# A change to a kernel

A Trainium2 kernel in raw Bass. Each change is traced through the code before it is run; then its result is given, and at the end why.

## The inputs

From the reference program:

~~~python
kernel_name = 'mk_seq_postln_d2_jaxref_r4_0bd434'
~~~

The reference program's inputs, by name, type and shape:

~~~text
L0_attn_x: float32 [2, 2048, 256]
L0_attn_W_in: float32 [1024, 256]
L0_attn_W_conv: float32 [512, 1, 4]
L0_attn_W_xproj: float32 [48, 512]
L0_attn_W_dt: float32 [512, 16]
L0_attn_b_dt: float32 [512]
L0_attn_A_log: float32 [512, 16]
L0_attn_D: float32 [512]
L0_attn_W_out: float32 [256, 512]
L0_ffn_W_in: float32 [2040, 256]
L0_ffn_b_in: float32 [2040]
L0_ffn_W_out: float32 [256, 2040]
L1_attn_Wq: float32 [256, 1024]
L1_attn_Wk: float32 [256, 256]
L1_attn_Wv: float32 [256, 256]
L1_attn_Wo: float32 [1024, 256]
L1_ffn_gate_w: float32 [64, 256]
L1_ffn_w_gate: float32 [64, 192, 256]
L1_ffn_w_up: float32 [64, 192, 256]
L1_ffn_w_down: float32 [64, 256, 192]
~~~

## The kernel

This version passes the check below. Parts that the changes do not touch are left out, as marked.

~~~python
# ... lines 1 to 4 stand in the diff
ACT = mybir.ActivationFunctionType
F32 = mybir.dt.float32
F32R = mybir.dt.float32r
P = 128
BATCH, LENGTH, DM = 2, 2048, 256
TOKENS = BATCH * LENGTH
KD = DM // P
class Tally:
    def __init__(self, sem, per=1, ahead=0):
        self.sem, self.per, self.ahead = sem, per, ahead
    def credit(self, eng):
        eng.sem_inc(self.sem, self.ahead * self.per)
    def at(self, rnd, k=None):
        return (rnd + self.ahead) * self.per + (self.per if k is None else k)
def mamba(nc, x_T, W_inT, conv_w, W_xprojT, W_dtT, b_dt, A_log, D_skip, sel_bc, ident, y_scr):
    DI, NST, RANK, TAPS = 512, 16, 16, 4
    DB = DI // P
    TC = 512
    CHUNKS = TOKENS // TC
    PER_SEQ = LENGTH // TC
    NBC = RANK + 2 * NST
    LOW = 64
# ... lines 27 to 39 stand in the diff
            return ctx.enter_context(nc.sbuf_tensor(name, shape, dt))
        def pb(name, shape):
            return ctx.enter_context(nc.psum_tensor(name, shape, F32))
        def tally(name, per=1, ahead=0):
            sems.append(nc.alloc_semaphore(name))
            return Tally(sems[-1], per, ahead)
        w_in = sb("w_in", [P, KD, 2 * DI])
        w_xp = sb("w_xp", [P, DB, PARTS])
        w_dt = sb("w_dt", [RANK, DI])
        taps = sb("taps", [P, DB, TAPS])
        dt_bias = sb("dt_bias", [P, DB])
        a_log = sb("a_log", [P, DB, NST])
        neg_a = sb("neg_a", [P, DB, NST])
        d_skip = sb("d_skip", [P, DB])
        sel = sb("sel", [PARTS, 2 * NST, P], F32R)
        idn = sb("idn1", [P, P])
        skip = sb("skip", [P, DB, P])
        xt = sb("xt", [P, 2, KD, TC])
# ... lines 58 to 79 stand in the diff
        xt_ld = [tally("xt_ld0", 16), tally("xt_ld1", 16)]
        sel_ready = tally("sel_ready")
# ... lines 82 to 111 stand in the diff
            def load(sem, *pairs):
                for dst, src in pairs:
                    with nc.allow_non_contiguous_dma(reason="small vectors, once"):
                        sp_eng.dma_start(dst, src).then_inc(sem, 16)
            load(front_ld.sem,
                 (w_in[:, :, :], W_inT.rearrange("(k p) n -> p k n", p=P)),
                 (taps[:, :, :], conv_w.rearrange("(d p) t -> p d t", p=P)))
            load(xt_ld[0].sem, (xt[:, 0, :, :], xT_view[:, :, 0:TC]))
            load(consts.sem,
# ... lines 121 to 123 left out
                 (w_dt[:, :], W_dtT),
                 (dt_bias[:, :], b_dt.rearrange("(d p) -> p d", p=P)),
                 (d_skip[:, :], D_skip.rearrange("(d p) -> p d", p=P)),
                 (idn[:, :], ident),
                 (sel_in[:, 0:NST, :], sel_bc[:, 0:NST, :]),
                 (sel_in[:, NST:, :], sel_bc[:, NST:, :]))
# ... lines 130 to 380 stand in the diff
                if t > 1:
                    pool.wait_ge(conv_step.sem, conv_step.at(k - 1, j * (TAPS - 1) + t - 1))
                nc.gpsimd.tensor_tensor(xc[:, k % 2, j, :], xc[:, k % 2, j, :], tapped[:, j % 2, t - 1, :],
                                        ALU.add).then_inc(conv_step.sem, 1)
            def halo(k):
                pool.wait_ge(tap_done.sem, tap_done.at(k))
                pool.sem_inc(pool_seen.sem)
                if (k + 1) % PER_SEQ:
                    ins = nc.gpsimd.tensor_copy(xraw[:, :, 0:TAPS - 1], xraw[:, :, TC:])
                else:
                    ins = nc.gpsimd.memset(xraw[:, :, 0:TAPS - 1], 0.0)
                ins.then_inc(halo_done.sem, 1)
            pool.wait_ge(consts.sem, 16 * CONSTS)
# ... lines 394 to 427 stand in the diff
                            ins = nc.vector.scalar_tensor_tensor(xc[:, 0, j, :], xraw[:, j, t:t + TC], taps[:, j, t:t + 1],
                                                                 xc[:, 0, j, :], ALU.mult, ALU.add)
                        ins.then_inc(tap_done.sem, 1)
            def low_parts(k):
# ... lines 432 to 491 stand in the diff
NT = TOKENS // P
def tree_ffn(nc, y_scr, x_rows, W_outT, F_inT, F_bias, F_outT, ident, x2_rows, x2_T):
    DI, PAR, DEPTH = 512, 8, 7
    NODES = 2 ** (DEPTH + 1) - 1
    WIDTH = PAR * NODES
    DB = DI // P
    LB = 4
    LC = WIDTH // LB
    NB = -(-WIDTH // P)
    TAIL = WIDTH - (NB - 1) * P
# ... lines 502 to 506 left out
    with ExitStack() as ctx:
        def sb(name, shape, dt=F32):
            return ctx.enter_context(nc.sbuf_tensor(name, shape, dt))
        def pb(name, shape):
            return ctx.enter_context(nc.psum_tensor(name, shape, F32))
        def tally(name, per=1, ahead=0):
            sems.append(nc.alloc_semaphore(name))
            return Tally(sems[-1], per, ahead)
# ... lines 515 to 518 left out
        idn = sb("idn2", [P, P])
# ... lines 520 to 536 left out
        ps_l = pb("ps_l", [P, LB, 512])
        ps_o = pb("ps_o", [P, 512])
        ps_d = pb("ps_d", [P, 512])
        ps_t = pb("ps_t", [P, 2, 4, P])
# ... lines 541 to 574 left out
        def _(sp):
# ... lines 576 to 578 left out
            load(0, slice(0, P))
            for dst, src, ready in (
                (w_out[:, :, :], W_outT.rearrange("(d p) n -> p d n", p=P), front_ld),
                (idn[:, :], ident, front_ld),
                (f_in[:, :, :], F_inT.rearrange("(k p) n -> p k n", p=P), consts),
                (f_bias[:, :], F_bias.rearrange("(o n) -> o n", o=1).to_broadcast((P, WIDTH)), consts),
            ):
                sp.dma_start(dst, src).then_inc(ready.sem, 16)
            load(1, slice(P, 2 * P))
# ... lines 588 to 595 left out
            load(0, slice(2 * P, 3 * P))
            with sp.Fori(0, NT // 2) as i:
                ahead = [sp.snap(((2 * i + s + 3) % NT) * P) for s in range(2)]
                here = [sp.snap((2 * i + s) * P) for s in range(2)]
                prev = [sp.snap(((2 * i + s + NT - 1) % NT) * P) for s in range(2)]
                for s in range(2):
# ... lines 602 to 605 left out
                    sp.dma_start(x2T_view[:, :, bass.ds(prev[s], P)], x2T[:, 1 - s, :, :]).then_inc(x2T_out[1 - s].sem, 16)
# ... lines 607 to 618 left out
        def _(pe):
# ... lines 620 to 625 left out
            def turn(t, use, blocks):
                pe.wait_ge(tr_ev.sem, tr_ev.at(t, use - 1))
                for b, (rows, src) in enumerate(blocks):
                    last = nc.tensor.transpose(ps_t[0:rows, use % 2, b, :], src, idn[:, :])
# ... lines 630 to 641 left out
            def nodes_out(t, s):
                pe.wait_ge(masked.sem, masked.at(t))
                flat = acts[:, s, :, :].rearrange("p a n -> p (a n)")
                for g in range(TG + 1):
                    if g < TG:
                        blocks = [(min(P, WIDTH - b * P), flat[:, b * P:min((b + 1) * P, WIDTH)]) for b in range(4 * g, 4 * g + 4)]
                        turn(t, 1 + g, blocks)
# ... lines 649 to 666 left out
            for k in range(KD):
                last = nc.tensor.transpose(ps_t[:, 1, k, :], x1[:, 0, k * P:(k + 1) * P], idn[:, :])
# ... lines 669 to 684 left out
        def _(act):
            def take(t, use, dst, src):
                act.wait_ge(tr_ps.sem, tr_ps.at(t, use + 1))
                return nc.scalar.activation(dst, src, ACT.Copy)
            def take_x(step, use, dst):
                take(step, use, dst, ps_t[:, use % 2, 0:KD, :]).then_inc(tr_ev.sem, 1)
            def gate(t, s, first=False):
# ... lines 692 to 694 left out
                nc.scalar.activation(acts[:, s, :, :], lg[:, s, :, :], ACT.Silu).then_inc(silu_done.sem, 1)
            def take_nodes(t, s):
                act.wait_ge(fo_ps.sem, fo_ps.at(t - 1))
                for g in range(TG):
                    whole = 4 if g < TG - 1 else 3
                    ins = take(t, 1 + g, mT[:, 4 * g:4 * g + whole, :], ps_t[:, (1 + g) % 2, 0:whole, :])
                    if whole < 4:
                        ins = nc.scalar.activation(mT[0:TAIL, NB - 1, :], ps_t[0:TAIL, (1 + g) % 2, 3, :], ACT.Copy)
                    ins.then_inc(tr_ev.sem, 1)
# ... lines 704 to 706 left out
            nc.scalar.activation(x1T[:, 0, :, :], ps_t[:, 1, 0:KD, :], ACT.Copy).then_inc(tr_ev.sem, 1)
# ... lines 708 to 719 left out
        def _(pool):
# ... lines 721 to 736 left out
        def _(dve):
# ... lines 738 to 742 left out
            def norm1(t, s, first=False):
# ... lines 744 to 751 left out
                nc.vector.tensor_scalar(x1[:, s, :], r1[:, s, :], mv[:, 0, 0:1], rstd[:, 0, :], ALU.subtract,
                                        ALU.mult).then_inc(x1_ready.sem, 1)
                dve.wait_ge(x1_ready.sem, x1_ready.at(t))
            def path(t, s):
# ... lines 756 to 760 left out
                for d in range(DEPTH):
# ... lines 762 to 766 left out
                    nc.vector.scalar_tensor_tensor(kids[:, :, :, 1], lg[:, s, :, lo:lo + n], 0.0, here, ALU.is_gt,
                                                   ALU.mult).then_inc(tree.sem, 1)
# ... lines 769 to 772 left out
                nc.vector.tensor_tensor(acts[:, s, :, :], acts[:, s, :, :], reach[:, s, :, :], ALU.mult).then_inc(masked.sem, 1)
# ... lines 774 to 776 left out
            def norm2(t, s, i):
# ... lines 778 to 785 left out
                nc.vector.tensor_scalar(x2[:, s, :], r2[:, :], mv[:, 1, 0:1], rstd[:, 1, :], ALU.subtract,
                                        ALU.mult).then_inc(x2_ready.sem, 1)
# ... lines 788 to 807 left out
HEADS, KV, HD = 16, 4, 64
GROUP = HEADS // KV
def qkv(nc, x2_T, Wqk, Wv, rope_q, rope_k, q_scr, k_scr, v_scr):
    TC = 512
    CHUNKS = TOKENS // TC
# ... lines 813 to 818 left out
    with ExitStack() as ctx:
        def sb(name, shape, dt=F32):
            return ctx.enter_context(nc.sbuf_tensor(name, shape, dt))
        def pb(name, shape):
            return ctx.enter_context(nc.psum_tensor(name, shape, F32))
        def tally(name, per=1, ahead=0):
            sems.append(nc.alloc_semaphore(name))
            return Tally(sems[-1], per, ahead)
# ... lines 827 to 834 left out
        ps_qk = pb("ps_qk", [P, 2, 2, TC])
# ... lines 836 to 838 left out
        xt_ld = [tally("xt3_ld0"), tally("xt3_ld1")]
# ... lines 840 to 849 left out
        def _(sp):
            sp.dma_start(xt[:, 0, :, :], xT_view[:, :, 0:TC]).then_inc(xt_ld[0].sem, 16)
# ... lines 852 to 854 left out
            for half in range(2):
                cols = slice(half * LENGTH // 2, (half + 1) * LENGTH // 2)
                for kind, src in enumerate((rope_q, rope_k)):
                    sp.dma_start(rope[:, kind, :, cols], src[:, :, cols]).then_inc(rope_ld[half].sem, 16)
                if half == 0:
                    sp.dma_start(xt[:, 1, :, :], xT_view[:, :, TC:2 * TC]).then_inc(xt_ld[1].sem, 16)
# ... lines 861 to 887 left out
        def _(pe):
# ... lines 889 to 908 left out
        def _(act):
# ... lines 910 to 917 left out
        def _(dve):
            odd_done.credit(dve)
            dve.wait_ge(rope_ld[0].sem, 32)
            with dve.Fori(0, CHUNKS // 2) as i:
                pos = [dve.snap(((2 * i + s) % (CHUNKS // 2)) * TC) for s in range(2)]
                dve.wait_ge(rope_ld[1].sem, rope_ld[1].at(i % 2 - 1))
                for s in range(2):
                    c = 2 * i + s
                    for p in range(PAIRS):
                        slot = (s * PAIRS + p) % 2
                        kind = p // KV
# ... lines 929 to 941 left out
def attention(nc, q_scr, k_scr, v_scr, ident, causal, attn):
    BAND = 4
    QT = LENGTH // P
    BANDS = QT // BAND
    CW = 512
    CB = CW // P
    UNITS = [(BANDS - 1 - k, k) for k in range(BANDS // 2)]
    NU = len(UNITS)
    CHUNKS = [[(s, j, c) for s in unit for j in range(BAND) for c in range(s + 1)] for unit in UNITS]
    GROUPS = [[(s, kb) for s in unit for kb in range(CB * (s + 1))] for unit in UNITS]
    STEPS = len(CHUNKS[0])
# ... lines 953 to 957 left out
    RING = 5
# ... lines 959 to 971 left out
    def blocks(s, j, c):
        return CB if c < s else j + 1
    def place(k, s, j, kb):
# ... lines 975 to 978 left out
    def use(k, g):
        return k * TURNS + g + (g > FOLD[k])
# ... lines 981 to 986 left out
    with ExitStack() as ctx:
        def sb(name, shape, dt=F32):
            return ctx.enter_context(nc.sbuf_tensor(name, shape, dt))
        def pb(name, shape):
            return ctx.enter_context(nc.psum_tensor(name, shape, F32))
        def tally(name, per=1, ahead=0):
            sems.append(nc.alloc_semaphore(name))
            return Tally(sems[-1], per, ahead)
        idn = sb("idn3", [P, P])
# ... lines 996 to 1053 left out
        def _(sp):
# ... lines 1055 to 1108 left out
        def _(pe):
# ... lines 1110 to 1129 left out
            def weigh(hx, group, k, g):
                s, kb = GROUPS[k][g]
                lo = max(0, kb - BAND * s) * P
                pe.wait_ge(t_out.sem, t_out.at(hx, use(k, g) + 1))
                if kb == 0:
                    pe.wait_ge(o_ev.sem, o_ev.at(hx, 2 * k + (s == UNITS[k][1])))
                if kb % BAND == 0:
                    pe.wait_ge(v_set.sem, v_set.at(group, V_ORDER.index(kb // BAND) + 1))
                for part in range(2):
                    last = nc.tensor.matmul(ps_o[:, lo:], vbuf[:, kb, :, :],
                                            probsT[:, g % SLOTS, part, lo:],
                                            start=kb == 0 and part == 0, stop=kb == BAND * s + BAND - 1 and part == 1)
                last.then_inc(pv_done.sem, 1)
# ... lines 1143 to 1189 left out
        def _(pool):
# ... lines 1191 to 1243 left out
        def _(act):
# ... lines 1245 to 1291 left out
        def _(dve):
# ... lines 1293 to 1370 left out
def route(nc, attn, x2_rows, Wo, gate_wT, ident, before, iota_e, v_first, base, e_base, iota_g, incl, no_place,
# ... lines 1372 to 1374 left out
    STEPS = 9
    sems = []
    with ExitStack() as ctx:
        def sb(name, shape, dt=F32):
            return ctx.enter_context(nc.sbuf_tensor(name, shape, dt))
        def pb(name, shape):
            return ctx.enter_context(nc.psum_tensor(name, shape, F32))
        def tally(name, per=1, ahead=0):
            sems.append(nc.alloc_semaphore(name))
            return Tally(sems[-1], per, ahead)
        w_o = sb("w_o", [P, AB, DM])
        w_g = sb("w_g", [P, KD, EXPERTS])
        idn = sb("idn4", [P, P])
# ... lines 1388 to 1390 left out
        at = sb("at", [P, 2, AD])
# ... lines 1392 to 1720 left out
        def sb(name, shape, dt=F32):
            return ctx.enter_context(nc.sbuf_tensor(name, shape, dt))
        def pb(name, shape):
            return ctx.enter_context(nc.psum_tensor(name, shape, F32))
        def tally(name, per=1, ahead=0):
            sems.append(nc.alloc_semaphore(name))
            return Tally(sems[-1], per, ahead)
        idn = sb("idn5", [P, P])
# ... lines 1729 to 1732 left out
        place = sb("place", [P, 2, 1], I32)
# ... lines 1734 to 1747 left out
        ps_y = pb("ps_y5", [P, 2, 512])
# ... lines 1749 to 1767 left out
        y_out = [tally("y5_out0", 16), tally("y5_out1", 16)]
# ... lines 1769 to 1956 left out
        def sb(name, shape, dt=F32):
            return ctx.enter_context(nc.sbuf_tensor(name, shape, dt))
        def tally(name, per=1, ahead=0):
            sems.append(nc.alloc_semaphore(name))
            return Tally(sems[-1], per, ahead)
# ... lines 1962 to 2069 left out
def constants():
# ... lines 2071 to 2073 left out
    RANK, NST = 16, 16
    n = np.arange(2 * NST)
    sel = np.zeros((64 + RANK + 2 * NST, 2 * NST, P), f)
# ... lines 2077 to 2120 left out
~~~

## The check

Each version is built for the chip and then run in the instruction-level simulator with its race detector on. The run must end, and the outputs must be finite and agree with the reference within bounds. A version can fail by a data race, a semaphore race, a deadlock, NaN or inf, wrong values, a read of memory that it has not written, or a refusal by the build. The simulator fills memory that was never written with NaN and refuses most reads of bytes that still belong to an earlier tile.

## Change 1, to the kernel above

~~~diff
--- before.py
+++ after.py
@@ -1,4 +1,5 @@
 from contextlib import ExitStack
+import itertools
 import concourse.bass as bass
 from concourse import mybir
 from concourse.alu_op_type import AluOpType as ALU
@@ -27,13 +28,24 @@
     PARTS = LOW + NBC
     HALVES = 2
     DH = DB // HALVES
-    XP, DT, Z = DB, DB + 1, 2 * DB + 1
-    USES = 3 * DB + 1
-    ADD_AT = (1, 2, 2, 3, 3, 4, 4, 5, 5, 6, 6, 7)
-    SKIP_AT, SILU_AT, XP_AT, DT_AT, Z_AT, DELTA_AT = 5, 8, 9, 10, 12, 14
-    SOFT_AT = (12, 13, 14)
+    STEPS = HALVES * NST
+    UNITS = CHUNKS * STEPS
+    RING, DRIVES = 3, 3
+    FIRST_USES, USES = 2 * DB + 1 + DH, 3 * DB + 1
+    B_AHEAD = 4
+    X_AT, Z1_AT, XP_AT, LOW_AT, DT_AT, Z0_AT = (1, 3, 5, 7), (9, 11), 18, 20, (21, 23, 25, 27), (29, 31)
+    TAP_AT = tuple(3 * j + 3 + h for j in range(DB) for h in range(2))
+    ADD_AT = tuple(3 * j + a for j in range(DB) for a in (5, 6, 6))
+    SILU_X_AT, SILU_Z1_AT, SILU_Z0_AT = (14, 16), 22, 2
+    SOFT_AT, DELTA_AT = (24, 28), (27, 31)
+    U1_AT, U0_AT = 2, 29
     y_out_view = y_scr.rearrange("(d p) t -> p d t", p=P)
     xT_view = x_T.rearrange("(k p) t -> p k t", p=P)
+    def use_of(kind, k, j=0):
+        place = {"z1": j - DH, "x": DH + j, "xp": DH + DB, "dt": DH + DB + 1 + j, "z0": DH + 2 * DB + 1 + j}[kind]
+        if kind == "z1":
+            return FIRST_USES + USES * k + place
+        return (place - DH) if k == 0 else FIRST_USES + USES * (k - 1) + place
     sems = []
     with ExitStack() as ctx:
         def sb(name, shape, dt=F32):
@@ -58,22 +70,23 @@
         xraw = sb("xraw", [P, DB, TC + TAPS - 1])
         tapped = sb("tapped", [P, 2, TAPS - 1, TC])
         xc = sb("xc", [P, 2, DB, TC])
-        sz = sb("sz", [P, 2, DB, TC])
+        sz = sb("sz", [P, DB, TC])
         dbc = sb("dbc", [PARTS, 2, TC], F32R)
-        dt_in = sb("dt_in", [RANK, 2, TC])
-        sp = sb("sp", [P, DB, TC])
+        dt_in = sb("dt_in", [RANK, TC])
+        sp = sb("sp", [P, DH, TC])
         delta = sb("delta", [P, 2, DB, TC])
-        u = sb("u", [P, 2, DB, TC])
-        dBx = sb("dBx", [P, 2, DB, TC])
-        h = sb("h", [P, 2, DB, TC])
-        hc = sb("hc", [P, 2, DB, TC])
-        b_sb = sb("b_sb", [P, 2, 1, TC])
-        yg = sb("yg", [P, DB, TC])
+        u = sb("u", [P, DB, TC])
+        dBx = sb("dBx", [P, DRIVES, DH, TC])
+        h = sb("h", [P, 2, DH, TC])
+        hc = sb("hc", [P, 2, DH, TC])
+        b_all = sb("b_all", [P, NST, TC])
+        yg = sb("yg", [P, HALVES, DH, TC])
         h_in = sb("h_in", [P, NST, DB])
-        sel_in = hc[0:PARTS, :, :, :].rearrange("p s d t -> p (s d t)").rearrange("p (n q) -> p n q", q=P)
-        ps_y = pb("ps_y", [P, DB, TC])
-        ps_a = pb("ps_a", [P, 2, TC])
-        ps_bc = pb("ps_bc", [P, 1, TC])
+        sel_in = b_all[0:PARTS, :, :].rearrange("p n t -> p (n t)")[:, 0:2 * NST * P].rearrange("p (n q) -> p n q", q=P)
+        ps_y = pb("ps_y", [P, DH, TC])
+        ps_a = pb("ps_a", [P, RING, TC])
+        ps_b = pb("ps_b", [P, TC])
+        ps_c = pb("ps_c", [P, 1, TC])
         ps_f = pb("ps_f", [P, TC])
         front_ld = tally("front_ld", 32)
         consts = tally("consts")
@@ -82,30 +95,35 @@
         zeroed = tally("zeroed")
         nega_step = tally("nega_step")
         skip_ready = tally("skip_ready", DB)
-        front_ps = tally("front_ps", USES)
-        front_ev = tally("front_ev", USES)
+        front_ps = tally("front_ps")
+        front_ev = tally("front_ev")
         high_done = tally("high_done")
         tap_done = tally("tap_done", DB * TAPS)
         conv_step = tally("conv_step", DB * (TAPS - 1))
         halo_done = tally("halo_done")
-        xc_ready = tally("xc_ready")
-        sz_ready = tally("sz_ready")
+        xc_ready = tally("xc_ready", HALVES)
+        sz_ready = tally("sz_ready", HALVES)
         sp_step = tally("sp_step", 3)
-        delta_ready = tally("delta_ready")
+        delta_ready = tally("delta_ready", HALVES)
         u_ready = tally("u_ready", HALVES)
         b_ready = tally("b_ready", NST)
         b_taken = tally("b_taken", NST)
-        c_ready = tally("c_ready", NST)
-        dA_ready = tally("dA_ready", NST * DB)
-        dbx_done = tally("dbx_done", NST * HALVES)
-        scan_done = tally("scan_done", NST * DB)
-        carry_done = tally("carry_done", NST)
+        c_ready = tally("c_ready")
+        dA_ready = tally("dA_ready", DH)
+        dbx_done = tally("dbx_done")
+        scan_done = tally("scan_done", DH)
+        carry_done = tally("carry_done")
         pool_seen = tally("pool_seen1")
-        hc_done = tally("hc_done", NST)
-        reduce_done = tally("reduce_done", NST)
-        ygated = tally("ygated")
-        y_out = tally("y_out", 16)
+        hc_done = tally("hc_done")
+        reduce_done = tally("reduce_done")
+        ygated = tally("ygated", HALVES)
+        y_out = [tally("y_out0", 16), tally("y_out1", 16)]
         CONSTS = 9
+        def parts_of(q):
+            return q // STEPS, q // NST % HALVES, q % NST
+        def carries(q):
+            return q // STEPS % PER_SEQ < PER_SEQ - 1
+        carry_no = list(itertools.accumulate([int(carries(q)) for q in range(UNITS)]))
         block = ctx.enter_context(nc.Block())
         @block.sync
         def _(sp_eng):
@@ -130,251 +148,253 @@
             load(xt_ld[1].sem, (xt[:, 1, :, :], xT_view[:, :, TC:2 * TC]))
             for c in range(CHUNKS):
                 if c + 2 < CHUNKS:
-                    sp_eng.wait_ge(front_ps.sem, front_ps.at(c))
+                    sp_eng.wait_ge(front_ps.sem, use_of("z1", c, DB - 1) + 1)
                     load(xt_ld[c % 2].sem, (xt[:, c % 2, :, :], xT_view[:, :, (c + 2) * TC:(c + 3) * TC]))
-                sp_eng.wait_ge(ygated.sem, ygated.at(c))
-                sp_eng.dma_start(y_out_view[:, :, c * TC:(c + 1) * TC], yg[:, :, :]).then_inc(y_out.sem, 16)
-            sp_eng.wait_ge(y_out.sem, y_out.at(CHUNKS - 1))
+                for hv in range(HALVES):
+                    sp_eng.wait_ge(ygated.sem, ygated.at(c, hv + 1))
+                    sp_eng.dma_start(y_out_view[:, hv * DH:(hv + 1) * DH, c * TC:(c + 1) * TC],
+                                     yg[:, hv, :, :]).then_inc(y_out[hv].sem, 16)
+            for hv in range(HALVES):
+                sp_eng.wait_ge(y_out[hv].sem, y_out[hv].at(CHUNKS - 1))
         @block.tensor
         def _(pe):
-            def use(k, j):
-                if k or j:
-                    pe.wait_ge(front_ev.sem, front_ev.at(k, j))
-            def in_proj(k, j, part):
-                use(k, j)
+            def freed(use):
+                if use:
+                    pe.wait_ge(front_ev.sem, use)
+            def in_proj(use, k, part):
+                freed(use)
                 for kd in range(KD):
                     last = nc.tensor.matmul(ps_f[:, :], w_in[:, kd, part * P:(part + 1) * P], xt[:, k % 2, kd, :],
                                             start=kd == 0, stop=kd == KD - 1)
                 last.then_inc(front_ps.sem, 1)
             def x_proj(k):
-                use(k, XP)
+                freed(use_of("xp", k))
                 pe.wait_ge(xc_ready.sem, xc_ready.at(k))
                 for d in range(DB):
                     last = nc.tensor.matmul(ps_f[0:PARTS, :], w_xp[:, d, :], xc[:, k % 2, d, :],
                                             start=d == 0, stop=d == DB - 1)
                 last.then_inc(front_ps.sem, 1)
             def dt_proj(k, d):
-                use(k, DT + d)
-                nc.tensor.matmul(ps_f[:, :], w_dt[:, d * P:(d + 1) * P], dt_in[:, k % 2, :],
+                freed(use_of("dt", k, d))
+                nc.tensor.matmul(ps_f[:, :], w_dt[:, d * P:(d + 1) * P], dt_in[:, :],
                                  start=True, stop=True).then_inc(front_ps.sem, 1)
             def spread_b(c, n):
                 if n == 0:
-                    pe.wait_ge(front_ev.sem, front_ev.at(c, XP + 1))
-                nc.tensor.matmul(ps_bc[:, 0, :], sel[:, n, :], dbc[:, c % 2, :],
-                                 start=True, stop=True).then_inc(b_ready.sem, 1)
-            def spread_c(c, n):
-                nc.tensor.matmul(ps_bc[:, 0, :], sel[:, NST + n, :], dbc[:, c % 2, :],
+                    pe.wait_ge(front_ev.sem, use_of("xp", c) + 1)
+                if c or n:
+                    pe.wait_ge(b_taken.sem, b_taken.at(c, n))
+                nc.tensor.matmul(ps_b[:, :], sel[:, n, :], dbc[:, c % 2, :], start=True, stop=True).then_inc(b_ready.sem, 1)
+            def spread_c(q):
+                c, _, n = parts_of(q)
+                nc.tensor.matmul(ps_c[:, 0, :], sel[:, NST + n, :], dbc[:, c % 2, :],
                                  start=True, stop=True).then_inc(c_ready.sem, 1)
-            def skip_part(c):
-                for d in range(DB):
-                    nc.tensor.matmul(ps_y[:, d, :], skip[:, d, :], xc[:, c % 2, d, :], start=False, stop=False)
-            def sum_states(c, n, blocks):
-                for d in blocks:
-                    last = nc.tensor.matmul(ps_y[:, d, :], idn[:, :], hc[:, n % 2, d, :],
-                                            start=n == 0, stop=n == NST - 1)
-                if blocks[-1] == DB - 1:
-                    last.then_inc(reduce_done.sem, 1)
+            def sum_states(q):
+                c, hv, n = parts_of(q)
+                if n == 0 and q:
+                    pe.wait_ge(ygated.sem, ygated.at(0, HALVES * c + hv))
+                for i in range(DH):
+                    last = nc.tensor.matmul(ps_y[:, i, :], idn[:, :], hc[:, q % 2, i, :], start=n == 0, stop=n == NST - 1)
+                last.then_inc(reduce_done.sem, 1)
+                if n == 1:
+                    for i in range(DH):
+                        d = hv * DH + i
+                        nc.tensor.matmul(ps_y[:, i, :], skip[:, d, :], xc[:, c % 2, d, :], start=False, stop=False)
             pe.wait_ge(front_ld.sem, 32)
             pe.wait_ge(xt_ld[0].sem, 16)
             for j in range(DB):
-                in_proj(0, j, j)
+                in_proj(use_of("x", 0, j), 0, j)
             pe.wait_ge(zeroed.sem, 2)
             pe.wait_ge(consts.sem, 16 * CONSTS)
             x_proj(0)
             for d in range(DB):
                 dt_proj(0, d)
-            pe.wait_ge(sel_ready.sem, 2)
-            spread_b(0, 0)
-            pe.wait_ge(b_taken.sem, b_taken.at(0, 1))
-            spread_b(0, 1)
-            pe.wait_ge(b_taken.sem, b_taken.at(0, 2))
-            spread_c(0, 0)
-            for j in range(DB):
-                in_proj(0, Z + j, DB + j)
+                if d == 0:
+                    pe.wait_ge(sel_ready.sem, 2)
+                    spread_c(0)
+                spread_b(0, d)
+            for j in range(DH):
+                in_proj(use_of("z0", 0, j), 0, DB + j)
             pe.wait_ge(skip_ready.sem, DB)
-            for c in range(CHUNKS):
-                k = c + 1
-                for n in range(NST):
-                    g = c * NST + n
-                    ahead = g + 2
-                    pe.wait_ge(hc_done.sem, g + 1)
-                    if ahead < CHUNKS * NST:
-                        spread_b(ahead // NST, ahead % NST)
-                    if k < CHUNKS:
-                        if n == 0:
-                            pe.wait_ge(xt_ld[k % 2].sem, 16 * (k // 2 + 1))
-                        if n < 2:
-                            in_proj(k, 2 * n, 2 * n)
-                        elif n in (DT_AT, DT_AT + 1):
-                            dt_proj(k, 2 * (n - DT_AT))
-                    if n == 0 and c:
-                        pe.wait_ge(ygated.sem, ygated.at(c - 1))
-                    sum_states(c, n, range(0, DH))
-                    if g + 1 < CHUNKS * NST:
-                        if ahead < CHUNKS * NST:
-                            pe.wait_ge(b_taken.sem, ahead + 1)
-                        spread_c((g + 1) // NST, (g + 1) % NST)
-                    sum_states(c, n, range(DH, DB))
-                    if n == SKIP_AT:
-                        skip_part(c)
-                    if k < CHUNKS:
-                        if n < 2:
-                            in_proj(k, 2 * n + 1, 2 * n + 1)
-                        elif n == XP_AT:
-                            x_proj(k)
-                        elif n in (DT_AT, DT_AT + 1):
-                            dt_proj(k, 2 * (n - DT_AT) + 1)
-                        elif n >= Z_AT:
-                            in_proj(k, Z + n - Z_AT, DB + n - Z_AT)
+            for q in range(UNITS):
+                c, hv, n = parts_of(q)
+                k, v = c + 1, q % STEPS
+                if hv == 0 and n + B_AHEAD < NST:
+                    spread_b(c, n + B_AHEAD)
+                elif hv and k < CHUNKS and n + B_AHEAD >= NST:
+                    spread_b(k, n + B_AHEAD - NST)
+                if v in Z1_AT:
+                    j = DH + Z1_AT.index(v)
+                    in_proj(use_of("z1", c, j), c, DB + j)
+                if k < CHUNKS:
+                    if v in X_AT:
+                        j = X_AT.index(v)
+                        if j == 0:
+                            pe.wait_ge(xt_ld[k % 2].sem, xt_ld[k % 2].at(k // 2))
+                        in_proj(use_of("x", k, j), k, j)
+                    elif v == XP_AT:
+                        x_proj(k)
+                    elif v in DT_AT:
+                        dt_proj(k, DT_AT.index(v))
+                    elif v in Z0_AT:
+                        j = Z0_AT.index(v)
+                        in_proj(use_of("z0", k, j), k, DB + j)
+                pe.wait_ge(hc_done.sem, hc_done.at(q))
+                if q + 1 < UNITS:
+                    spread_c(q + 1)
+                sum_states(q)
         @block.scalar
         def _(act):
-            def evac(k, j):
-                act.wait_ge(front_ps.sem, front_ps.at(k, j + 1))
-                if j < DB:
-                    if k:
-                        act.wait_ge(halo_done.sem, halo_done.at(k - 1))
-                    ins = nc.scalar.activation(xraw[:, j, TAPS - 1:], ps_f[:, :], ACT.Copy)
-                elif j == XP:
-                    nc.scalar.activation(dt_in[:, k % 2, :], ps_f[0:RANK, :], ACT.Copy)
-                    nc.scalar.activation(dbc[:, k % 2, :], ps_f[0:PARTS, :], ACT.Copy).then_inc(high_done.sem, 1)
-                    return
-                elif j < Z:
-                    ins = nc.scalar.activation(delta[:, k % 2, j - DT, :], ps_f[:, :], ACT.Identity,
-                                               bias=dt_bias[:, j - DT:j - DT + 1])
-                else:
-                    if k > 1:
-                        act.wait_ge(ygated.sem, ygated.at(k - 2))
-                    ins = nc.scalar.activation(sz[:, k % 2, j - Z, :], ps_f[:, :], ACT.Copy)
-                ins.then_inc(front_ev.sem, 1)
+            def exp_tables():
+                nc.scalar.preload_act_table_set("natural_log_exp_and_others")
+            def evac_x(k, j):
+                act.wait_ge(front_ps.sem, use_of("x", k, j) + 1)
+                if k:
+                    act.wait_ge(halo_done.sem, halo_done.at(k - 1))
+                nc.scalar.activation(xraw[:, j, TAPS - 1:], ps_f[:, :], ACT.Copy).then_inc(front_ev.sem, 1)
+            def evac_xp(k):
+                act.wait_ge(front_ps.sem, use_of("xp", k) + 1)
+                nc.scalar.activation(dt_in[:, :], ps_f[0:RANK, :], ACT.Copy)
+                nc.scalar.activation(dbc[:, k % 2, :], ps_f[0:PARTS, :], ACT.Copy).then_inc(high_done.sem, 1)
+            def evac_dt(k, d):
+                act.wait_ge(front_ps.sem, use_of("dt", k, d) + 1)
+                nc.scalar.activation(delta[:, k % 2, d, :], ps_f[:, :], ACT.Identity,
+                                     bias=dt_bias[:, d:d + 1]).then_inc(front_ev.sem, 1)
+            def evac_z(kind, k, j):
+                act.wait_ge(front_ps.sem, use_of(kind, k, j) + 1)
+                if k:
+                    act.wait_ge(ygated.sem, ygated.at(k - 1, j // DH + 1))
+                nc.scalar.activation(sz[:, j, :], ps_f[:, :], ACT.Copy).then_inc(front_ev.sem, 1)
             def tap(k, j, t):
-                act.wait_ge(front_ev.sem, front_ev.at(k, j + 1))
+                act.wait_ge(front_ev.sem, use_of("x", k, j) + 1)
                 if j >= 2 and t == 1:
                     act.wait_ge(conv_step.sem, conv_step.at(k - 1, (j - 1) * (TAPS - 1)))
                 nc.scalar.activation(tapped[:, j % 2, t - 1, :] if t else xc[:, k % 2, j, :], xraw[:, j, t:t + TC],
                                      ACT.Copy, scale=taps[:, j, t:t + 1]).then_inc(tap_done.sem, 1)
-            def silu_xc(k):
+            def silu_x(k, hv):
+                blocks = slice(hv * DH, (hv + 1) * DH)
                 if k:
-                    act.wait_ge(conv_step.sem, conv_step.at(k - 1))
-                nc.scalar.activation(xc[:, k % 2, :, :], xc[:, k % 2, :, :], ACT.Silu).then_inc(xc_ready.sem, 1)
-            def silu_z(k):
-                act.wait_ge(front_ev.sem, front_ev.at(k, USES))
-                nc.scalar.activation(sz[:, k % 2, :, :], sz[:, k % 2, :, :], ACT.Silu).then_inc(sz_ready.sem, 1)
-            def softplus(k, part):
+                    act.wait_ge(conv_step.sem, conv_step.at(k - 1, (hv + 1) * DH * (TAPS - 1)))
+                nc.scalar.activation(xc[:, k % 2, blocks, :], xc[:, k % 2, blocks, :], ACT.Silu).then_inc(xc_ready.sem, 1)
+            def silu_z(c, hv):
+                blocks = slice(hv * DH, (hv + 1) * DH)
+                act.wait_ge(front_ev.sem, use_of("z1" if hv else "z0", c, (hv + 1) * DH - 1) + 1)
+                nc.scalar.activation(sz[:, blocks, :], sz[:, blocks, :], ACT.Silu).then_inc(sz_ready.sem, 1)
+            def softplus(k, hv, part):
+                rnd = HALVES * k + hv
                 if part == 0:
-                    act.wait_ge(front_ev.sem, front_ev.at(k, Z))
-                    if k:
-                        act.wait_ge(delta_ready.sem, delta_ready.at(k - 1))
-                    ins = nc.scalar.activation(sp[:, :, :], delta[:, k % 2, :, :], ACT.Abs)
+                    act.wait_ge(front_ev.sem, use_of("dt", k, (hv + 1) * DH - 1) + 1)
+                    if rnd:
+                        act.wait_ge(delta_ready.sem, rnd)
+                    ins = nc.scalar.activation(sp[:, :, :], delta[:, k % 2, hv * DH:(hv + 1) * DH, :], ACT.Abs)
                 elif part == 1:
-                    act.wait_ge(sp_step.sem, sp_step.at(k, 1))
+                    act.wait_ge(sp_step.sem, sp_step.at(rnd, 1))
                     ins = nc.scalar.activation(sp[:, :, :], sp[:, :, :], ACT.Exp, scale=-1.0)
                 else:
-                    act.wait_ge(sp_step.sem, sp_step.at(k, 2))
+                    act.wait_ge(sp_step.sem, sp_step.at(rnd, 2))
                     ins = nc.scalar.activation(sp[:, :, :], sp[:, :, :], ACT.Ln, bias=1.0)
                 ins.then_inc(sp_step.sem, 1)
-            def take_b(g):
-                act.wait_ge(b_ready.sem, g + 1)
-                if g >= 2:
-                    act.wait_ge(dbx_done.sem, HALVES * (g - 1))
-                nc.scalar.activation(b_sb[:, g % 2, 0, :], ps_bc[:, 0, :], ACT.Copy).then_inc(b_taken.sem, 1)
-            def decay(g, d):
-                c, n = g // NST, g % NST
-                if n == 0 and d == 0:
-                    act.wait_ge(delta_ready.sem, delta_ready.at(c))
-                s = g * DB + d
-                if s >= 2:
-                    act.wait_ge(scan_done.sem, s - 1)
-                nc.scalar.activation(ps_a[:, s % 2, :], delta[:, c % 2, d, :], ACT.Exp,
+            def take_b(c, n):
+                act.wait_ge(b_ready.sem, b_ready.at(c, n + 1))
+                if c:
+                    act.wait_ge(dbx_done.sem, STEPS * (c - 1) + NST + n + 1)
+                nc.scalar.activation(b_all[:, n, :], ps_b[:, :], ACT.Copy).then_inc(b_taken.sem, 1)
+            def decay(s):
+                if s >= UNITS * DH:
+                    return
+                c, hv, n = parts_of(s // DH)
+                d = hv * DH + s % DH
+                if n == 0 and s % DH == 0:
+                    act.wait_ge(delta_ready.sem, delta_ready.at(c, hv + 1))
+                if s >= RING:
+                    act.wait_ge(scan_done.sem, s - RING + 1)
+                nc.scalar.activation(ps_a[:, s % RING, :], delta[:, c % 2, d, :], ACT.Exp,
                                      scale=neg_a[:, d, n:n + 1]).then_inc(dA_ready.sem, 1)
-            def carry(g):
-                act.wait_ge(scan_done.sem, DB * (g + 1))
-                nc.scalar.activation(h_in[:, g % NST, :], h[:, g % 2, :, TC - 1], ACT.Copy).then_inc(carry_done.sem, 1)
+            def carry(q):
+                _, hv, n = parts_of(q)
+                act.wait_ge(scan_done.sem, scan_done.at(q))
+                nc.scalar.activation(h_in[:, n, hv * DH:(hv + 1) * DH], h[:, q % 2, :, TC - 1], ACT.Copy).then_inc(carry_done.sem, 1)
             act.wait_ge(zeroed.sem, 2)
             for j in range(DB):
-                evac(0, j)
+                evac_x(0, j)
             act.wait_ge(tap_done.sem, DB * TAPS)
-            silu_xc(0)
+            for hv in range(HALVES):
+                silu_x(0, hv)
+            exp_tables()
             act.wait_ge(consts.sem, 16 * CONSTS)
             nc.scalar.activation(neg_a[:, :, :], a_log[:, :, :], ACT.Exp).then_inc(nega_step.sem, 1)
             act.wait_ge(nega_step.sem, 1)
             nc.scalar.activation(neg_a[:, :, :], neg_a[:, :, :], ACT.Copy, scale=-1.0).then_inc(nega_step.sem, 1)
             act.wait_ge(nega_step.sem, 2)
-            for j in range(XP, Z):
-                evac(0, j)
-            for part in range(3):
-                softplus(0, part)
-            take_b(0)
-            take_b(1)
-            decay(0, 0)
-            decay(0, 1)
+            evac_xp(0)
+            for hv in range(HALVES):
+                for d in range(hv * DH, (hv + 1) * DH):
+                    evac_dt(0, d)
+                    take_b(0, d)
+                for part in range(3):
+                    softplus(0, hv, part)
+                if hv == 0:
+                    for s in range(RING):
+                        decay(s)
             for d in range(DB):
                 nc.scalar.activation(skip[:, d, :], idn[:, :], ACT.Copy, scale=d_skip[:, d:d + 1]).then_inc(skip_ready.sem, 1)
-            for j in range(Z, USES):
-                evac(0, j)
-            for c in range(CHUNKS):
-                k = c + 1
-                for n in range(NST):
-                    g = c * NST + n
-                    more = g + 1 < CHUNKS * NST
-                    front = k < CHUNKS
-                    decay(g, 2)
-                    if n == 0 and c:
-                        evac(c, USES - 1)
-                    if front:
-                        if n in (1, 2):
-                            evac(k, 2 * n - 2)
-                        elif n == DT_AT:
-                            evac(k, XP)
-                        elif n in (DT_AT + 1, DT_AT + 2):
-                            evac(k, DT + 2 * (n - DT_AT - 1))
-                        elif n > Z_AT:
-                            evac(k, Z + n - Z_AT - 1)
-                    decay(g, 3)
-                    if more:
-                        decay(g + 1, 0)
-                    if front:
-                        if n in (1, 2):
-                            evac(k, 2 * n - 1)
-                        elif n in (DT_AT + 1, DT_AT + 2):
-                            evac(k, DT + 2 * (n - DT_AT - 1) + 1)
-                    if more:
-                        decay(g + 1, 1)
-                    if c % PER_SEQ < PER_SEQ - 1:
-                        carry(g)
-                    if front:
-                        if n in (1, 2):
-                            for t in range(2):
-                                tap(k, 0, 2 * (n - 1) + t)
-                        elif n in (3, 4, 5):
-                            for t in range(TAPS):
-                                tap(k, n - 2, t)
-                        elif n in SOFT_AT:
-                            softplus(k, n - SOFT_AT[0])
-                    if n == SILU_AT:
-                        if front:
-                            silu_xc(k)
-                        silu_z(c)
-                    if g + 2 < CHUNKS * NST:
-                        take_b(g + 2)
+            evac_z("z0", 0, 0)
+            for q in range(UNITS):
+                c, hv, n = parts_of(q)
+                k, v = c + 1, q % STEPS
+                decay(DH * q + RING)
+                if v == 0:
+                    evac_z("z0", c, DH - 1)
+                if v - 1 in Z1_AT:
+                    evac_z("z1", c, DH + Z1_AT.index(v - 1))
+                if k < CHUNKS:
+                    if v - 1 in X_AT:
+                        evac_x(k, X_AT.index(v - 1))
+                    elif v - 1 in DT_AT:
+                        evac_dt(k, DT_AT.index(v - 1))
+                    elif v - 1 == Z0_AT[0]:
+                        evac_z("z0", k, 0)
+                    if v - 1 == XP_AT:
+                        evac_xp(k)
+                decay(DH * q + RING + 1)
+                if carries(q):
+                    carry(q)
+                if hv == 0 and n + B_AHEAD < NST:
+                    take_b(c, n + B_AHEAD)
+                elif hv and k < CHUNKS and n + B_AHEAD >= NST:
+                    take_b(k, n + B_AHEAD - NST)
+                if v == SILU_Z0_AT:
+                    silu_z(c, 0)
+                    exp_tables()
+                if v == SILU_Z1_AT:
+                    silu_z(c, 1)
+                    exp_tables()
+                if k < CHUNKS:
+                    if v in TAP_AT:
+                        i = TAP_AT.index(v)
+                        for t in range(2):
+                            tap(k, i // 2, 2 * (i % 2) + t)
+                    if v in SILU_X_AT:
+                        silu_x(k, SILU_X_AT.index(v))
+                        exp_tables()
+                    for half, at in enumerate(SOFT_AT):
+                        if 0 <= v - at < 3:
+                            softplus(k, half, v - at)
         @block.gpsimd
         def _(pool):
-            def drive(g, half):
-                c = g // NST
-                blocks = slice(half * DH, (half + 1) * DH)
-                if half == 0:
-                    pool.wait_ge(b_taken.sem, g + 1)
-                    if g >= 2:
-                        pool.wait_ge(scan_done.sem, DB * (g - 1))
-                if g % NST == 0:
-                    pool.wait_ge(u_ready.sem, u_ready.at(c, half + 1))
-                nc.gpsimd.tensor_tensor(dBx[:, g % 2, blocks, :], u[:, c % 2, blocks, :],
-                                        b_sb[:, g % 2, :, :].to_broadcast((P, DH, TC)), ALU.mult).then_inc(dbx_done.sem, 1)
-            def make_u(k, half):
-                blocks = slice(half * DH, (half + 1) * DH)
-                if half == 0:
-                    pool.wait_ge(delta_ready.sem, delta_ready.at(k))
-                    pool.wait_ge(xc_ready.sem, xc_ready.at(k))
-                nc.gpsimd.tensor_tensor(u[:, k % 2, blocks, :], delta[:, k % 2, blocks, :], xc[:, k % 2, blocks, :],
+            def drive(q):
+                c, hv, n = parts_of(q)
+                pool.wait_ge(b_taken.sem, b_taken.at(c, n + 1))
+                if q >= DRIVES:
+                    pool.wait_ge(scan_done.sem, scan_done.at(q - DRIVES))
+                if n == 0:
+                    pool.wait_ge(u_ready.sem, u_ready.at(c, hv + 1))
+                nc.gpsimd.tensor_tensor(dBx[:, q % DRIVES, :, :], u[:, hv * DH:(hv + 1) * DH, :],
+                                        b_all[:, n:n + 1, :].to_broadcast((P, DH, TC)), ALU.mult).then_inc(dbx_done.sem, 1)
+            def make_u(k, hv):
+                blocks = slice(hv * DH, (hv + 1) * DH)
+                pool.wait_ge(delta_ready.sem, delta_ready.at(k, hv + 1))
+                pool.wait_ge(xc_ready.sem, xc_ready.at(k, hv + 1))
+                nc.gpsimd.tensor_tensor(u[:, blocks, :], delta[:, k % 2, blocks, :], xc[:, k % 2, blocks, :],
                                         ALU.mult).then_inc(u_ready.sem, 1)
             def add_tap(k, j, t):
                 pool.wait_ge(tap_done.sem, tap_done.at(k, j * TAPS + t + 1))
@@ -394,34 +414,32 @@
             for part in range(2):
                 half = slice(part * NST, (part + 1) * NST)
                 nc.gpsimd.tensor_copy(sel[:, half, :], sel_in[:, half, :]).then_inc(sel_ready.sem, 1)
-            for half in range(HALVES):
-                make_u(0, half)
-                drive(0, half)
-            for c in range(CHUNKS):
+            halo(0)
+            make_u(0, 0)
+            drive(0)
+            drive(1)
+            for q in range(UNITS):
+                c, v = q // STEPS, q % STEPS
                 k = c + 1
-                for n in range(NST):
-                    g = c * NST + n
-                    if n == NST - 1:
-                        for half in range(HALVES):
-                            if k < CHUNKS:
-                                make_u(k, half)
-                                drive(g + 1, half)
-                    else:
-                        for half in range(HALVES):
-                            drive(g + 1, half)
-                    if k < CHUNKS:
-                        if n == 0:
-                            halo(c)
-                        for i, at in enumerate(ADD_AT):
-                            if at == n:
-                                add_tap(k, i // (TAPS - 1), i % (TAPS - 1) + 1)
+                if q + 2 < UNITS:
+                    drive(q + 2)
+                if v == U1_AT:
+                    make_u(c, 1)
+                if k < CHUNKS:
+                    if v == U0_AT:
+                        make_u(k, 0)
+                    if v == U0_AT - 1:
+                        halo(k)
+                    for i, at in enumerate(ADD_AT):
+                        if at == v:
+                            add_tap(k, i // (TAPS - 1), i % (TAPS - 1) + 1)
         @block.vector
         def _(dve):
             def first_taps():
                 for t in range(TAPS):
                     for j in range(DB):
                         if t == 0:
-                            dve.wait_ge(front_ev.sem, front_ev.at(0, j + 1))
+                            dve.wait_ge(front_ev.sem, j + 1)
                             ins = nc.vector.tensor_scalar(xc[:, 0, j, :], xraw[:, j, 0:TC], taps[:, j, 0:1], None, ALU.mult)
                         else:
                             dve.wait_ge(tap_done.sem, (t - 1) * DB + j + 1)
@@ -432,60 +450,60 @@
                 dve.wait_ge(high_done.sem, high_done.at(k))
                 nc.vector.tensor_tensor(dbc[LOW:PARTS, k % 2, :], ps_f[LOW:PARTS, :], dbc[LOW:PARTS, k % 2, :].bitcast(F32),
                                         ALU.subtract).then_inc(front_ev.sem, 1)
-            def make_delta(k):
-                dve.wait_ge(sp_step.sem, sp_step.at(k))
-                nc.vector.scalar_tensor_tensor(delta[:, k % 2, :, :], delta[:, k % 2, :, :], 0.0, sp[:, :, :],
+            def make_delta(k, hv):
+                blocks = slice(hv * DH, (hv + 1) * DH)
+                dve.wait_ge(sp_step.sem, sp_step.at(HALVES * k + hv))
+                nc.vector.scalar_tensor_tensor(delta[:, k % 2, blocks, :], delta[:, k % 2, blocks, :], 0.0, sp[:, :, :],
                                                ALU.max, ALU.add).then_inc(delta_ready.sem, 1)
-            def scan(g):
-                c, n = g // NST, g % NST
+            def scan(q):
+                c, hv, n = parts_of(q)
                 first = c % PER_SEQ == 0
                 if not first:
-                    dve.wait_ge(carry_done.sem, carry_done.at(c - 1 - c // PER_SEQ, n + 1))
-                if g >= 2 and (g - 2) // NST % PER_SEQ < PER_SEQ - 1:
-                    prev = (g - 2) // NST
-                    dve.wait_ge(carry_done.sem, carry_done.at(prev - prev // PER_SEQ, (g - 2) % NST + 1))
-                for d in range(DB):
-                    s = g * DB + d
+                    dve.wait_ge(carry_done.sem, carry_no[q - STEPS])
+                if q >= 2 and carries(q - 2):
+                    dve.wait_ge(carry_done.sem, carry_no[q - 2])
+                dve.wait_ge(dbx_done.sem, dbx_done.at(q))
+                for i in range(DH):
+                    s, d = q * DH + i, hv * DH + i
                     dve.wait_ge(dA_ready.sem, s + 1)
-                    if d % DH == 0:
-                        dve.wait_ge(dbx_done.sem, HALVES * g + d // DH + 1)
-                    nc.vector.tensor_tensor_scan(h[:, g % 2, d, :], ps_a[:, s % 2, :], dBx[:, g % 2, d, :],
+                    nc.vector.tensor_tensor_scan(h[:, q % 2, i, :], ps_a[:, s % RING, :], dBx[:, q % DRIVES, i, :],
                                                  0.0 if first else h_in[:, n, d:d + 1], ALU.mult, ALU.add
                                                  ).then_inc(scan_done.sem, 1)
-            def weigh(g):
-                dve.wait_ge(c_ready.sem, g + 1)
-                dve.wait_ge(scan_done.sem, DB * (g + 1))
-                if g >= 2:
-                    dve.wait_ge(reduce_done.sem, g - 1)
-                nc.vector.tensor_tensor(hc[:, g % 2, :, :], h[:, g % 2, :, :], ps_bc[:, :, :].to_broadcast((P, DB, TC)),
+            def weigh(q):
+                dve.wait_ge(c_ready.sem, c_ready.at(q))
+                dve.wait_ge(scan_done.sem, scan_done.at(q))
+                if q >= 2:
+                    dve.wait_ge(reduce_done.sem, reduce_done.at(q - 2))
+                nc.vector.tensor_tensor(hc[:, q % 2, :, :], h[:, q % 2, :, :], ps_c[:, :, :].to_broadcast((P, DH, TC)),
                                         ALU.mult).then_inc(hc_done.sem, 1)
-            def gate_out(c):
-                dve.wait_ge(reduce_done.sem, reduce_done.at(c))
+            def gate_out(c, hv):
+                dve.wait_ge(reduce_done.sem, STEPS * c + NST * (hv + 1))
                 if c:
-                    dve.wait_ge(y_out.sem, y_out.at(c - 1))
-                dve.wait_ge(sz_ready.sem, sz_ready.at(c))
-                nc.vector.tensor_tensor(yg[:, :, :], ps_y[:, :, :], sz[:, c % 2, :, :], ALU.mult).then_inc(ygated.sem, 1)
+                    dve.wait_ge(y_out[hv].sem, y_out[hv].at(c - 1))
+                dve.wait_ge(sz_ready.sem, sz_ready.at(c, hv + 1))
+                nc.vector.tensor_tensor(yg[:, hv, :, :], ps_y[:, :, :], sz[:, hv * DH:(hv + 1) * DH, :],
+                                        ALU.mult).then_inc(ygated.sem, 1)
             nc.vector.memset(xraw[:, :, 0:TAPS - 1], 0.0).then_inc(zeroed.sem, 1)
             nc.vector.memset(w_xp[:, :, NBC:LOW], 0.0).then_inc(zeroed.sem, 1)
             dve.wait_ge(zeroed.sem, 2)
             dve.wait_ge(front_ld.sem, 32)
             first_taps()
             low_parts(0)
-            make_delta(0)
-            dve.wait_ge(sel_ready.sem, 2)
-            for c in range(CHUNKS):
-                k = c + 1
-                for n in range(NST):
-                    g = c * NST + n
-                    scan(g)
-                    if n == 0 and c:
-                        gate_out(c - 1)
-                    if k < CHUNKS and n == DT_AT:
+            for hv in range(HALVES):
+                make_delta(0, hv)
+            for q in range(UNITS):
+                c, hv, n = parts_of(q)
+                k, v = c + 1, q % STEPS
+                scan(q)
+                if n == 0 and q:
+                    gate_out(c if hv else c - 1, 1 - hv)
+                if k < CHUNKS:
+                    if v == LOW_AT:
                         low_parts(k)
-                    weigh(g)
-                    if k < CHUNKS and n == DELTA_AT:
-                        make_delta(k)
-            gate_out(CHUNKS - 1)
+                    if v in DELTA_AT:
+                        make_delta(k, DELTA_AT.index(v))
+                weigh(q)
+            gate_out(CHUNKS - 1, 1)
     nc.clear_and_free_semaphores(sems)
     nc.all_engine_barrier()
 EPS = 1e-5
~~~

### Trace

1. The hunks, in order.
 - `import itertools` is added.
 - Constants: STEPS=32, UNITS=256, RING=DRIVES=3, FIRST_USES=2·4+1+2=11, USES=13. New tables of step numbers and `use_of`, which numbers the uses of `ps_f`.
 - Buffers: `sz`, `u`, `dt_in`, `sp`, `h`, `hc` shrink, `dBx` has three slots of two blocks, and `b_all` replaces `b_sb` and also holds `sel_in`. PSUM becomes `ps_y`, `ps_a`, `ps_b`, `ps_c`, `ps_f`.
 - Semaphores: new `per` values, `front_ps` and `front_ev` counted singly, `y_out` split in two, and `carry_no` added.
 - Sync: x reloads wait on the last z1 use, and the output leaves by halves.
 - Tensor, scalar, gpsimd, vector: the loop runs over 256 half-chunk units.

2. Space. In KiB per partition, `sz` −8, `dt_in` −2, `sp` −4, `u` −8, `dBx` −4, `h` −8, `hc` −8, `b_sb` to `b_all` +28: net −14. PSUM banks are 2+3+1+1+1=8, exactly the eight the Trainium skill's PSUM page gives. `sel_in` needs 32·128=4096 elements of the 8192 in a `b_all` row. Space closes.

3. Is `sel_in` overwritten too early? `take_b(0, 0)` writes `b_all` after `b_ready` reaches 1. PE issues `spread_b(0, 0)` only after `pe.wait_ge(sel_ready.sem, 2)`, which both Pool copies of `sel_in` raise. Closed by that line.

4. Numbering from `use_of`. For k=0: x 0..3, xp 4, dt 5..8, z0 9..10, eleven uses. For z1 of chunk c: 11+13c and 12+13c. For x of chunk k=1: places 2..5 give 13..16; xp 17; dt 18..21; z0 22, 23. So the numbers put z1 of chunk 0 before x of chunk 1.

5. Prologue on PE. `in_proj` for x takes uses 0..3, each with `freed(use)`. `x_proj(0)` waits `front_ev` ≥ 4; `low_parts(0)` raises it to 5. `dt_proj(0, 0)` waits for 5. `spread_c(0)` then reads `dbc` safely, as it follows that wait. `spread_b(0, 1)` waits `b_taken` ≥ 1, and ACT issues `take_b(0, 0)` right after `evac_dt(0, 0)`. The pairs go on alternately to d=3.
 Could `softplus(0, 0, ...)` between them block? It needs `front_ev` ≥ 7, met by `evac_dt(0, 1)`, and DVE's `make_delta(0, 0)` needs `sp_step` 3. The three first decays wait for `delta_ready` 1. Then `evac_dt(0, 2)` waits for `front_ps` 8, and PE can supply it. `softplus(0, 1, 0)` waits for `delta_ready` 1 before reusing `sp`. No block.

6. End of prologue. PE issues z0 uses 9 and 10; use 10 waits for `front_ev` ≥ 10, given by `evac_z("z0", 0, 0)`. `skip_ready` reaches 4 before that evacuation. Pool passes `halo(0)` after 16 taps, then `make_u(0, 0)`, `drive(0)`, `drive(1)`.

7. Unit q=0. PE: `spread_b(0, 4)` waits `b_taken` ≥ 4, already met. ACT: `decay(3)` waits `scan_done` ≥ 1, then `evac_z("z0", 0, 1)` raises `front_ev` to 11, then `decay(4)` waits for 2, `carry(0)` for 2, and `take_b(0, 4)`. DVE: `scan(0)` has `dbx_done` 1 and `dA_ready` 2, and `weigh(0)` has `c_ready` 1, so `hc_done` becomes 1. PE then issues `spread_c(1)` and `sum_states(0)`. Slots of `ps_a` go 0,1,2,0,1, each rewritten only after its scan. Nothing unordered appears here.

8. Unit q=1 on PE. `spread_b(0, 5)` waits `b_taken` ≥ 5, met by ACT. `v in Z1_AT` is false, since `Z1_AT` is (9, 11). `v in X_AT` is true, since `X_AT` is (1, 3, 5, 7). With j=0, `xt_ld[1]` reaches 16, and `in_proj(use_of("x", 1, 0), 1, 0)` calls `freed(13)`: `pe.wait_ge(front_ev.sem, 13)`.

9. Who can bring `front_ev` from 11 to 13? It is raised by `evac_x`, `evac_dt`, `evac_z` and `low_parts`.
 - All eleven uses issued so far are counted: four x, one xp, four dt, two z0.
 - Uses 11 and 12 are z1 of chunk 0. PE issues them at v=9 and v=11, behind the blocked wait on the same engine.
 - Is there an earlier z1 issue in the prologue? Its last loop is `for j in range(DH)` with "z0" only. So PE never passes.

10. The others run out too. ACT at q=1 does `decay(5)`, `decay(6)`, `carry(1)`, `take_b(0, 5)`. At q=2 it does `decay(7)` if scans allow, then `v - 1 in X_AT` calls `evac_x(1, 0)`, which waits `front_ps` ≥ 14 while it stands at 11. DVE finishes `scan(1)`, `weigh(1)` with `c_ready` 2 and `scan(2)`, then `weigh(2)` waits for `c_ready` 3, which needs PE. Pool waits for `scan_done`, `b_taken` or taps. Sync waits for front use 13 or `ygated` 1. Every engine is stopped.

11. Remaining places, briefly. `carry_no` counts units of chunks 0..2 and 4..6, so `carry_no[q - STEPS]` for c=1 gives the carries 1..32: consistent. The wait in `take_b`, `STEPS * (c - 1) + NST + n + 1`, covers the second half's read of row n. `gate_out` waits 16 then 32 reductions for c=0, right. `exp_tables` calls a builder method whose body is not printed; the ScalarE page of the Trainium skill confirms that the named set exists and holds both exp and ln.

12. Weighing. Up to q=0 each access checked has its wait. At q=1 PE demands the release of two uses that it issues itself eight and ten units later. This depends on no timing, so it occurs on every schedule, before any output is written. The forecast is a deadlock: `use_of` numbers z1 before x, while `X_AT` comes before `Z1_AT`.

Verdict before the run: it deadlocks (chance of passing: 2 in 100).

### Result

The version deadlocked.

~~~text
DeadlockException: Deadlock detected!
simulate(): machine quiescent with 42 timeline(s) still parked — deadlock:
  core 0 I-169: parked on SemWait { wait: SyncWait { sync_type: semaphore, id: 109, ant_name: Some("front_ev"), wait_mode: sem_ge_imm, wait_value: Some(13), wait_reg: None }, receive_overhead_ns: 29 }
  core 0 I-1846: parked on SemWait { wait: SyncWait { sync_type: semaphore, id: 108, ant_name: Some("front_ps"), wait_mode: sem_ge_imm, wait_value: Some(14), wait_reg: None }, receive_overhead_ns: 4 }
  core 0 I-4310: parked on SemWait { wait: SyncWait { sync_type: semaphore, id: 120, ant_name: Some("b_taken"), wait_mode: sem_ge_imm, wait_value: Some(7), wait_reg: None }, receive_overhead_ns: 8 }
[cut]
~~~

## Trying a fix

Step 9 found it. I-169 is PE's `freed(13)`, with `front_ev` at 11; I-1846 is ACT's `evac_x(1, 0)` wanting `front_ps` 14; I-4310 is Pool's `drive(6)` wanting `b_taken` 7. `use_of` must number x before z1, including the last chunk without following x.

~~~diff
--- before.py
+++ after.py
@@ -43,8 +43,10 @@
     xT_view = x_T.rearrange("(k p) t -> p k t", p=P)
     def use_of(kind, k, j=0):
-        place = {"z1": j - DH, "x": DH + j, "xp": DH + DB, "dt": DH + DB + 1 + j, "z0": DH + 2 * DB + 1 + j}[kind]
+        place = {"x": j, "z1": DB + j - DH, "xp": DH + DB, "dt": DH + DB + 1 + j, "z0": DH + 2 * DB + 1 + j}[kind]
         if kind == "z1":
-            return FIRST_USES + USES * k + place
-        return (place - DH) if k == 0 else FIRST_USES + USES * (k - 1) + place
+            return FIRST_USES + USES * k + place - (DB if k == CHUNKS - 1 else 0)
+        if k == 0:
+            return place if kind == "x" else place - DH
+        return FIRST_USES + USES * (k - 1) + place
     sems = []
     with ExitStack() as ctx:
~~~

Chunk 0 keeps uses 0 to 10. Then x takes 11 to 14, z1 15 and 16, xp 17, dt 18 to 21, z0 22 and 23: the order PE issues. In chunk 7, z0 ends at 101 and z1 takes 102 and 103. Sync's reload still waits for the last z1 use. No buffer grows. The chief risk is a later race or deadlock that unit 1 hid; the recounted taps, gates and slots look ordered. Chance of passing: 86 in 100.

The patched version passed the check.

The pass bears out the renumbering and shows no second fault; the patched version was not run on a chip. It cures the fault, adds no wait and gives up neither an overlap nor any part of the change. No run tested the last-chunk term alone. "`use_of` must number x before z1" holds only while the step tables stand: tables issuing z1 first would also agree.

## Why change 1 failed

The rule comes from the code: a counting wait must not ask for increments that depend on work issued after it on its own engine. Before the change, `front_ev.at(k, j)` numbered x, xp, dt and z in the order in which PE issued them, which protected these lines. A chip would hang too, since the Trainium skill's page on debugging hangs lists unsatisfiable semaphore waits as a cause (not run).

The trace in hindsight. The forecast was right. Steps 8 and 9 decided it, and the message bears out step 10's stops on ACT and Pool, though the trace did not give Pool's value. The content of `exp_tables`, left open in step 11, did not bear on the stop. The patched version changes only `use_of`, and its pass supports the other waits and the eight PSUM banks checked in steps 2 to 11.

To carry over. When a change numbers the uses of a shared buffer by formula and issues them from a separate step table, write out both orders for one full round and the last. Where each use waits for as many releases as its number, the first use whose number exceeds the count of uses already issued blocks its engine.
